# A change to a kernel

A Trainium2 kernel in Tile for eight cores. Each change is traced through the code before it is run; then its result is given, and at the end why.

## The kernel

This version passes the check below. Lines that stand in the diff are not repeated here, as marked.

~~~python
import concourse.bass as bass
import concourse.tile as tile
from concourse import mybir
BF = mybir.dt.bfloat16
HF = mybir.dt.float16
F32 = mybir.dt.float32
AF = mybir.ActivationFunctionType
ALU = mybir.AluOpType
NB = 8
L = 144
NT = NB * L
D = 128
NE = 16
SHIFT = 48.0
def input_shard_spec():
    return {"x": (("core_a", "core_b", "hbm"), None, None, None)}
def kernel(tc, ins, outs):
    nc = tc.nc
    ins = {k: v[:] for k, v in ins.items()}
# ... lines 20 to 62 stand in the diff
        edn = ins["L0_ffn_expert_down"].rearrange("e d f -> (e d) f")
        nc.sync.dma_start_transpose(out=WguT[:, NE], in_=ins["L0_ffn_shared_gate_up"])
        nc.sync.dma_start_transpose(out=WdnT[:, NE], in_=ins["L0_ffn_shared_down"])
# ... lines 66 to 122 stand in the diff
            DVE.tensor_copy(out=wqT[:], in_=pq_[:, 0:3])
            wvb = cp.tile([128, 136], BF, name="wvb")
            DVE.tensor_copy(out=wvb[:, 0:128], in_=pq_[:, 2])
# ... lines 126 to 197 stand in the diff
                    b = pk_ * 4 + j
# ... lines 199 to 322 stand in the diff
            (recv,) = cc.sems
            inc = cc.remote_dma_broadcast_einops(every[:], mine, remote_sem=recv, repeat="R p f -> S p R f")
            cc.wait_inc(recv, inc, acquire=[every[:]])
        ofl = out.rearrange("b n d -> (b n) d")
        for r in range(8):
            nc.sync.dma_start(out=ofl[r * NT:(r + 1) * NT].rearrange("(c p j) d -> p c (j d)", c=3, j=3),
                              in_=every[:, r].rearrange("p (c f) -> p c f", c=3))
~~~

## The check

Each version is built for the chip and then run in the instruction-level simulator with its race detector on. The run must end, and the outputs must be finite and agree with the reference within bounds. A version can fail by a data race, a semaphore race, a deadlock, NaN or inf, wrong values, a read of memory that it has not written, or a refusal by the build. The simulator fills memory that was never written with NaN and refuses most reads of bytes that still belong to an earlier tile. Tile gives a tile its slot at its first write; tiles of one tag take their slots in the order in which the code first writes them, while other ready work may be reordered; a deadlock over slots is found when the kernel is built.

## Change 1, to the kernel above

~~~diff
--- before.py
+++ after.py
@@ -20,43 +20,47 @@
     out = outs[0][:]
     x = ins["x"]
     PE, ACT, DVE, POOL = nc.tensor, nc.scalar, nc.vector, nc.gpsimd
+    def toks(ap, c, j):
+        return ap[:, 384 * c:384 * c + 384].rearrange("p (a j) -> p j a", j=3)[:, j]
     with tc.sbuf_pool(name="const", bufs=1) as cp, \
          tc.sbuf_pool(name="big", bufs=1) as big, \
          tc.sbuf_pool(name="work", bufs=2) as wk, \
          tc.tile_pool(name="dram", bufs=1, space=bass.MemoryType.DRAM) as dr:
+        ACT.preload_act_table_set("natural_log_exp_and_others")
+        ident = cp.tile([128, 128], BF, name="ident")
+        DVE.memset(ident[:], 0.0)
+        POOL.affine_select(out=ident[:], in_=ident[:], pattern=[[-1, 128]], compare_op=ALU.not_equal,
+                           fill=1.0, base=0, channel_multiplier=1)
         Wt = cp.tile([128, 784], BF, name="Wt")
         nc.sync.dma_start(out=Wt[:, 0:768], in_=ins["L0_tok_W"])
-        X = big.tile([128, 4, 11, 208], BF, name="X")
-        order = [0, 2, 1, 3]
-        engs = [nc.sync, nc.scalar]
+        X = big.tile([128, 2, 11, 416], BF, name="X")
+        engs = [ACT, nc.sync, POOL]
         k = 0
         for blk in range(2):
-            for half in range(2):
+            for j in range(4):
                 for c in range(3):
-                    for bb in range(2):
-                        engs[k % 2].dma_start(
-                            out=X[64 * half + 16 * c:64 * half + 16 * c + 16, blk * 2 + bb],
-                            in_=x[blk * 4 + half * 2 + bb, c].rearrange("(pw p1) w -> p1 pw w", p1=16))
-                        k += 1
+                    engs[k % 3].dma_start(
+                        out=X[32 * j + 8 * c:32 * j + 8 * c + 8, blk],
+                        in_=x[blk * 4 + j, c].rearrange("(pw p1h p1l) w -> p1h pw (p1l w)", p1h=8, p1l=2))
+                    k += 1
         wqkv = cp.tile([128, 3, 128], BF, name="wqkv")
+        wd = cp.tile([128, 128], BF, name="wd")
+        wsm = cp.tile([32, 128], BF, name="wsm")
+        vec = cp.tile([4, 128], BF, name="vec")
+        pos = cp.tile([1, L], BF, name="pos")
+        ebias = cp.tile([128, NE], BF, name="ebias")
+        nc.sync.dma_start(out=vec[0:1], in_=ins["L0_tok_b"].unsqueeze(0))
+        nc.sync.dma_start(out=vec[1:2], in_=ins["L0_tok_cls_token"][0])
+        nc.sync.dma_start(out=vec[2:3], in_=ins["L0_attn_bd"].unsqueeze(0))
+        nc.sync.dma_start(out=vec[3:4], in_=ins["L0_attn_bd"].unsqueeze(0))
         for i, n in enumerate(("L0_attn_Wq", "L0_attn_Wk", "L0_attn_Wv")):
-            nc.gpsimd.dma_start(out=wqkv[:, i], in_=ins[n])
-        wsm = cp.tile([32, 128], BF, name="wsm")
-        nc.gpsimd.dma_start(out=wsm[0:8], in_=ins["L0_attn_Wb"])
-        nc.gpsimd.dma_start(out=wsm[8:16], in_=ins["L0_attn_mixing"])
-        nc.gpsimd.dma_start(out=wsm[16:32], in_=ins["L0_ffn_gate_w"])
-        vec = cp.tile([4, 128], BF, name="vec")
-        nc.gpsimd.dma_start(out=vec[0:1], in_=ins["L0_tok_b"].unsqueeze(0))
-        nc.gpsimd.dma_start(out=vec[1:2], in_=ins["L0_tok_cls_token"][0])
-        nc.gpsimd.dma_start(out=vec[2:3], in_=ins["L0_attn_bd"].unsqueeze(0))
-        nc.gpsimd.dma_start(out=vec[3:4], in_=ins["L0_attn_bd"].unsqueeze(0))
-        wd = cp.tile([128, 128], BF, name="wd")
-        nc.gpsimd.dma_start(out=wd[:], in_=ins["L0_attn_Wd"])
-        pos = cp.tile([1, L], BF, name="pos")
-        nc.gpsimd.dma_start(out=pos[:], in_=ins["L0_tok_pos_emb"][0].rearrange("n o -> o n"))
-        ebias = cp.tile([128, NE], BF, name="ebias")
-        nc.gpsimd.dma_start(out=ebias[:], in_=ins["L0_ffn_expert_bias"].unsqueeze(0).partition_broadcast(128)
-                            if False else ins["L0_ffn_expert_bias"].unsqueeze(0).to_broadcast([128, NE]))
+            nc.sync.dma_start(out=wqkv[:, i], in_=ins[n])
+        nc.sync.dma_start(out=wsm[0:8], in_=ins["L0_attn_Wb"])
+        nc.sync.dma_start(out=wsm[8:16], in_=ins["L0_attn_mixing"])
+        nc.sync.dma_start(out=wsm[16:32], in_=ins["L0_ffn_gate_w"])
+        nc.sync.dma_start(out=wd[:], in_=ins["L0_attn_Wd"])
+        nc.sync.dma_start(out=pos[:], in_=ins["L0_tok_pos_emb"][0].rearrange("n o -> o n"))
+        nc.sync.dma_start(out=ebias[:], in_=ins["L0_ffn_expert_bias"].unsqueeze(0).to_broadcast([128, NE]))
         WguT = big.tile([128, NE + 1, 256], BF, name="WguT")
         WdnT = big.tile([128, NE + 1, 128], BF, name="WdnT")
         egu = ins["L0_ffn_expert_gate_up"].rearrange("e f d -> (e f) d")
@@ -66,57 +70,79 @@
         for i in range(4):
             nc.sync.dma_start_transpose(out=WguT[:, 4 * i:4 * i + 4].rearrange("p a b -> p (a b)"), in_=egu[1024 * i:1024 * i + 1024])
             nc.sync.dma_start_transpose(out=WdnT[:, 4 * i:4 * i + 4].rearrange("p a b -> p (a b)"), in_=edn[512 * i:512 * i + 512])
-        ident = cp.tile([128, 128], BF, name="ident")
-        POOL.memset(ident[:], 0.0)
-        POOL.affine_select(out=ident[:], in_=ident[:], pattern=[[-1, 128]], compare_op=ALU.not_equal,
-                           fill=1.0, base=0, channel_multiplier=1)
         IC = cp.tile([128, 2, 128], BF, name="IC")
         POOL.tensor_copy(out=IC[:, 0], in_=ident[:])
         POOL.tensor_scalar(out=IC[:, 1], in0=ident[:], scalar1=-1.0 / 128, scalar2=None, op0=ALU.add)
         ones = cp.tile([128, 128], BF, name="ones")
         POOL.memset(ones[:], 1.0 / 128)
-        one1 = cp.tile([1, 128], BF, name="one1")
+        one1 = cp.tile([1, L], BF, name="one1")
         POOL.memset(one1[:], 1.0)
         cst = cp.tile([128, 2], F32, name="cst")
         POOL.memset(cst[:, 0:1], 1e-5)
         POOL.memset(cst[:, 1:2], -SHIFT)
+        zini = cp.tile([1, 4, 32], BF, name="zini")
+        POOL.memset(zini[:], 1.0)
+        POOL.memset(zini[:, :, 0:8], 0.0)
+        Sel = cp.tile([128, 4, 2, 4, 32], BF, name="Sel")
+        DVE.tensor_copy(out=Sel[:].rearrange("p j g h i -> p j (g h) i"),
+                        in_=ident[:].rearrange("p (j r) -> p j r", j=4)[:, :, 0:8].unsqueeze(3).to_broadcast([128, 4, 8, 32]))
         hT = big.tile([128, NB, L], HF, name="hT")
         hTf = hT[:].rearrange("p b l -> p (b l)")
-        xn = big.tile([128, NT + 16], HF, name="xn")
-        POOL.memset(xn[:, NT:NT + 16], 0.0)
+        xns = []
+        for i in range(2):
+            xns.append(big.tile([128, 592], HF, name="xn%d" % i))
+            POOL.memset(xns[i][:, 576:592], 0.0)
         kT = big.tile([128, NB, L], HF, name="kT")
         krem = big.tile([128, NB, 32], HF, name="krem")
-        POOL.memset(krem[:], 0.0)
-        vw = big.tile([128, NB, 8, 48], HF, name="vw")
-        vwr = big.tile([128, NB, 8, 48], HF, name="vwr")
-        POOL.memset(vwr[:], 0.0)
+        DVE.memset(krem[:].rearrange("p b s -> p (b s)").bitcast(mybir.dt.uint32), 0)
+        vw = big.tile([128, NB, 8, 32], HF, name="vw")
+        vwr = big.tile([128, NB, 8, 32], HF, name="vwr")
+        wz = big.tile([128, NB, 8, 8], HF, name="wz")
+        wzr = big.tile([128, NB, 8, 8], HF, name="wzr")
+        for t in (vw, vwr, wz, wzr):
+            DVE.memset(t[:].rearrange("p b h s -> p (b h s)").bitcast(mybir.dt.uint32), 0)
         ctxn = big.tile([128, 2, NT], HF, name="ctxn")
         x2 = big.tile([128, NT], HF, name="x2")
+        gts = {}
+        gdr = dr.tile([3, NE, 384], HF, name="gdr")
+        wbc = big.tile([128, 3, NE, 384], HF, name="wbc")
         with tc.psum_pool(name="ps", bufs=1) as ps:
-            wdp = cp.tile([128, 8, 32], BF, name="wdp")
-            POOL.memset(wdp[:], 0.0)
-            DVE.tensor_copy(out=wdp[:, :, 0:16], in_=wd[:].rearrange("p (h i) -> p h i", i=16))
-            pv_ = ps.tile([128, 4], BF, name="pv_", tag="mm", bufs=2)
+            def mm(shape, dt=F32):
+                return ps.tile(shape, dt, name="mm", tag="mm", bufs=2)
+            def sp():
+                return ps.tile([128, 2, 512], F32, name="S", tag="S", bufs=2)
+            Wp = cp.tile([128, 32, 128], BF, name="Wp")
+            Wr = cp.tile([128, 32, 4, 32], BF, name="Wr")
+            DVE.memset(Wr[:, :, :, 24:32].rearrange("p s j k -> p (s j) k"), 0.0)
+            wsrc = Wt[:, 0:768].rearrange("d (p1h p1l p2 c) -> d (p1l p2) c p1h", p1h=8, p1l=2, p2=16)
+            for i, (j, fn) in enumerate(((0, DVE.tensor_copy), (1, ACT.copy), (2, POOL.tensor_copy), (3, DVE.tensor_copy))):
+                fn(out=Wr[:, :, j, 0:24].rearrange("d s (c p) -> d s c p", c=3), in_=wsrc)
+            for q in range(4):
+                pw_ = mm([128, 8, 128], BF)
+                for j in range(8):
+                    PE.transpose(pw_[:, j], Wr[:, q * 8 + j].rearrange("p r k -> p (r k)"), ident[:])
+                (DVE.tensor_copy if q % 2 == 0 else ACT.copy)(out=Wp[:, q * 8:q * 8 + 8], in_=pw_[:])
+            vcol = cp.tile([128, 4], F32, name="vcol")
+            pv_ = mm([128, 4], BF)
             PE.transpose(pv_[:, 0:4], vec[:], ident[0:4, 0:4])
-            vcol = cp.tile([128, 4], F32, name="vcol")
             DVE.tensor_copy(out=vcol[:], in_=pv_[:])
-            DVE.tensor_copy(out=wdp[:, 0, 16:17], in_=vcol[:, 2:3])
-            Wp = cp.tile([128, 16, 128], BF, name="Wp")
-            Wr = cp.tile([128, 16, 2, 64], BF, name="Wr")
-            POOL.memset(Wr[:], 0.0)
-            wsrc = Wt[:, 0:768].rearrange("d (p1 p2 c) -> d p2 c p1", p1=16, p2=16)
-            DVE.tensor_copy(out=Wr[:, :, 0, 0:48].rearrange("d p2 (c p1) -> d p2 c p1", c=3), in_=wsrc)
-            ACT.copy(out=Wr[:, :, 1, 0:48].rearrange("d p2 (c p1) -> d p2 c p1", c=3), in_=wsrc)
-            for q in range(2):
-                pw_ = ps.tile([128, 8, 128], BF, name="pw_", tag="mm", bufs=2)
-                for j in range(8):
-                    p2 = q * 8 + j
-                    PE.transpose(pw_[:, j], Wr[:, p2].rearrange("p r k -> p (r k)"), ident[:])
-                (DVE.tensor_copy if q == 0 else ACT.copy)(out=Wp[:, q * 8:q * 8 + 8], in_=pw_[:])
+            DVE.tensor_copy(out=hT[:, :, 0], in_=vcol[:, 1:2].to_broadcast([128, NB]))
+            def embed(blk):
+                st = [sp(), sp()]
+                for s in range(32):
+                    p1l, p2 = s // 16, s % 16
+                    for j in range(4):
+                        rhs = X[32 * j:32 * j + 24, blk].rearrange("p pw (l ph q) -> p l q pw ph", l=2, q=16)[:, p1l, p2]
+                        PE.matmul(st[j // 2][:, j % 2, 0:143], lhsT=Wp[32 * j:32 * j + 24, s], rhs=rhs,
+                                  start=(s == 0), stop=(s == 31), tile_position=(32 * j, 0))
+                for i in range(2):
+                    b0 = blk * 4 + i * 2
+                    ACT.activation(out=hT[:, b0:b0 + 2, 1:L], in_=st[i][:, :, 0:143], func=AF.Identity, bias=vcol[:, 0:1])
+            embed(0)
             wqT = cp.tile([128, 3, 128], BF, name="wqT")
             wsT = cp.tile([128, 32], F32, name="wsT")
             wsTb = cp.tile([128, 32], BF, name="wsTb")
-            pq_ = ps.tile([128, 4, 128], BF, name="pq_", tag="mm", bufs=2)
+            pq_ = mm([128, 4, 128], BF)
             for i in range(3):
                 PE.transpose(pq_[:, i], wqkv[:, i], ident[:])
             PE.transpose(pq_[:, 3, 0:32], wsm[:], ident[0:32, 0:32])
@@ -126,72 +152,61 @@
             DVE.tensor_copy(out=wvb[:, 128:136], in_=pq_[:, 3, 0:8])
             DVE.tensor_copy(out=wsT[:], in_=pq_[:, 3, 0:32])
             DVE.tensor_copy(out=wsTb[:], in_=pq_[:, 3, 0:32])
+            embed(1)
+            wdp = cp.tile([128, 8, 32], BF, name="wdp")
+            POOL.memset(wdp[:], 0.0)
             wdT = cp.tile([128, 2, 2, 128], HF, name="wdT")
-            pd_ = ps.tile([128, 2, 256], F32, name="pd_", tag="mm", bufs=2)
-            for g in range(2):
-                PE.matmul(pd_[:, g], lhsT=wdp[:, 4 * g:4 * g + 4].rearrange("p a b -> p (a b)"),
-                          rhs=IC[:].rearrange("p a b -> p (a b)"), start=True, stop=True)
-            DVE.tensor_copy(out=wdT[:].rearrange("p g c d -> p (g c d)"), in_=pd_[:].rearrange("p g c -> p (g c)"))
-            DVE.tensor_copy(out=hT[:, :, 0], in_=vcol[:, 1:2].to_broadcast([128, NB]))
-            pe_tiles = {}
-            for blk in range(2):
-                for half in range(2):
-                    pe_tiles[half] = ps.tile([128, 2, 143], F32, name="pe%d" % half, tag="S", bufs=2,
-                                             padded_shape=None) if False else ps.tile([128, 512], F32, name="pe%d" % half, tag="emb%d" % half, bufs=1)
-                for p2 in range(16):
-                    for half in range(2):
-                        src = X[64 * half:64 * half + 48, blk * 2:blk * 2 + 2]
-                        rhs = src.rearrange("p b pw (ph p2) -> p p2 b pw ph", p2=16)[:, p2]
-                        rhs = rhs.rearrange("p b pw ph -> p (b pw) ph")
-                        PE.matmul(pe_tiles[half][:, 0:286], lhsT=Wp[64 * half:64 * half + 48, p2], rhs=rhs,
-                                  start=(p2 == 0), stop=(p2 == 15))
-                for half in range(2):
-                    b0 = blk * 4 + half * 2
-                    ACT.activation(out=hT[:, b0:b0 + 2, 1:L], in_=pe_tiles[half][:, 0:286].rearrange("p (b n) -> p b n", b=2),
-                                   func=AF.Identity, bias=vcol[:, 0:1])
+            def wd_prep():
+                POOL.tensor_copy(out=wdp[:, :, 0:16], in_=wd[:].rearrange("p (h i) -> p h i", i=16))
+                POOL.tensor_copy(out=wdp[:, 0, 16:17], in_=vcol[:, 2:3])
+                pd_ = mm([128, 2, 256])
+                for g in range(2):
+                    PE.matmul(pd_[:, g], lhsT=wdp[:, 4 * g:4 * g + 4].rearrange("p a b -> p (a b)"),
+                              rhs=IC[:].rearrange("p a b -> p (a b)"), start=True, stop=True)
+                DVE.tensor_copy(out=wdT[:].rearrange("p g c d -> p (g c d)"), in_=pd_[:].rearrange("p g c -> p (g c)"))
             def layernorm(hc, dst):
                 sq = wk.tile([128, 288], BF, name="sq")
                 ACT.activation(out=sq[:], in_=hc, func=AF.Square)
-                var = ps.tile([128, 288], F32, name="var", tag="mm", bufs=2)
+                var = mm([128, 288])
                 PE.matmul(var[:], lhsT=ones[:], rhs=sq[:], start=True, stop=True)
                 rs = wk.tile([128, 288], F32, name="rs")
                 ACT.activation(out=rs[:], in_=var[:], func=AF.Ln, bias=cst[:, 0:1])
                 ACT.activation(out=rs[:], in_=rs[:], func=AF.Exp, scale=-0.5)
                 DVE.tensor_tensor(out=dst, in0=hc, in1=rs[:], op=ALU.mult)
-            qms = {}
-            for q in range(4):
+            qms, Es, Ers = {}, {}, {}
+            def qkv(q):
                 t0 = q * 288
-                hc = ps.tile([128, 288], F32, name="hc", tag="mm", bufs=2)
+                hc = mm([128, 288])
                 PE.matmul(hc[:], lhsT=IC[:, 1], rhs=hTf[:, t0:t0 + 288], start=True, stop=True)
-                layernorm(hc[:], xn[:, t0:t0 + 288])
-                xq = xn[:, t0:t0 + 288]
-                pk = ps.tile([128, 288], F32, name="pk", tag="mm", bufs=2)
+                xq = xns[q // 2][:, (q % 2) * 288:(q % 2) * 288 + 288]
+                layernorm(hc[:], xq)
+                pk = mm([128, 288])
                 PE.matmul(pk[:], lhsT=wqT[:, 1], rhs=xq, start=True, stop=True)
-                DVE.tensor_copy(out=kT[:, 2 * q:2 * q + 2].rearrange("p b l -> p (b l)"), in_=pk[:])
-                POOL.tensor_copy(out=krem[:, 2 * q:2 * q + 2, 0:16], in_=kT[:, 2 * q:2 * q + 2, 128:144])
-                pq = ps.tile([128, 288], F32, name="pq", tag="mm", bufs=2)
+                pq = mm([128, 288])
                 PE.matmul(pq[:], lhsT=wqT[:, 0], rhs=xq, start=True, stop=True)
                 qs = wk.tile([128, 288], HF, name="qs")
                 DVE.tensor_copy(out=qs[:], in_=pq[:])
+                DVE.tensor_copy(out=kT[:, 2 * q:2 * q + 2].rearrange("p b l -> p (b l)"), in_=pk[:])
+                POOL.tensor_copy(out=krem[:, 2 * q:2 * q + 2, 0:16], in_=kT[:, 2 * q:2 * q + 2, 128:144])
                 qm = wk.tile([128, 8, 288], HF, name="qm", tag="qm", bufs=4)
                 qms[q] = qm
                 for h in range(8):
-                    DVE.tensor_scalar(out=qm[:, h], in0=qs[:], scalar1=wsT[:, 8 + h:9 + h], scalar2=None, op0=ALU.mult)
-                pvt = ps.tile([128, 2, 136], F32, name="pvt", tag="mm", bufs=2)
+                    (POOL if h in (3, 7) else DVE).tensor_scalar(out=qm[:, h], in0=qs[:], scalar1=wsT[:, 8 + h:9 + h], scalar2=None, op0=ALU.mult)
+                pvt = mm([128, 2, 136])
                 for b in range(2):
-                    PE.matmul(pvt[:, b], lhsT=xn[:, t0 + b * L:t0 + b * L + 128], rhs=wvb[:], start=True, stop=True)
+                    PE.matmul(pvt[:, b], lhsT=xq[:, b * L:b * L + 128], rhs=wvb[:], start=True, stop=True)
                 wex = wk.tile([128, 2, 8], F32, name="wex")
                 ACT.activation(out=wex[:], in_=pvt[:, :, 128:136], func=AF.Exp, scale=0.25)
                 for b in range(2):
                     DVE.tensor_tensor(out=vw[:, 2 * q + b, :, 0:16], in0=pvt[:, b, 0:128].rearrange("p (h i) -> p h i", i=16),
                                       in1=wex[:, b].unsqueeze(2).to_broadcast([128, 8, 16]), op=ALU.mult)
-                    POOL.tensor_copy(out=vw[:, 2 * q + b, :, 16:48], in_=wex[:, b].unsqueeze(2).to_broadcast([128, 8, 32]))
-            Ers = {}
-            def rem_pack(pk_):
-                pvr = ps.tile([128, 136], F32, name="pvr", tag="mm", bufs=2)
+                POOL.tensor_copy(out=vw[:, 2 * q:2 * q + 2, :, 16], in_=wex[:])
+                POOL.tensor_copy(out=wz[:, 2 * q:2 * q + 2].rearrange("p b h s -> p b (h s)")[:, :, 0:64:9], in_=wex[:])
+            def v_rem(pk_):
+                pvr = mm([128, 136])
                 for j in range(4):
-                    t = (pk_ * 4 + j) * L + 128
-                    PE.matmul(pvr[32 * j:32 * j + 32], lhsT=xn[:, t:t + 32], rhs=wvb[:], start=True, stop=True)
+                    t = j * L + 128
+                    PE.matmul(pvr[32 * j:32 * j + 32], lhsT=xns[pk_][:, t:t + 32], rhs=wvb[:], start=True, stop=True)
                 wexr = wk.tile([128, 8], F32, name="wexr")
                 ACT.activation(out=wexr[:], in_=pvr[:, 128:136], func=AF.Exp, scale=0.25)
                 for j in range(4):
@@ -199,124 +214,170 @@
                     r = slice(32 * j, 32 * j + 16)
                     DVE.tensor_tensor(out=vwr[r, b, :, 0:16], in0=pvr[r, 0:128].rearrange("p (h i) -> p h i", i=16),
                                       in1=wexr[r].unsqueeze(2).to_broadcast([16, 8, 16]), op=ALU.mult)
-                    DVE.tensor_copy(out=vwr[r, b, :, 16:48], in_=wexr[r].unsqueeze(2).to_broadcast([16, 8, 32]))
+                    POOL.tensor_copy(out=vwr[r, b, :, 16], in_=wexr[r])
+                    POOL.tensor_copy(out=wzr[r, b].rearrange("p h s -> p (h s)")[:, 0:64:9], in_=wexr[r])
+            def expS(dst, S):
+                ACT.activation(out=dst.rearrange("p (a h) l -> p a (h l)", a=2), in_=S[:, :, 0:288],
+                               func=AF.Exp, scale=0.25, bias=cst[:, 1:2])
+            def scores(b):
+                E = wk.tile([128, 8, L], BF, name="E", tag="E", bufs=8)
+                for hg in range(2):
+                    S = sp()
+                    for hh in range(2):
+                        h = hg * 4 + hh * 2
+                        PE.matmul(S[:, hh, 0:288], lhsT=kT[:, b, 0:128],
+                                  rhs=qms[b // 2][:, h:h + 2, (b % 2) * L:(b % 2) * L + L], start=True, stop=True)
+                    expS(E[:, hg * 4:hg * 4 + 4], S)
+                Es[b] = E
+            def scores_rem(pk_):
                 Er = wk.tile([128, 8, L], BF, name="Er", tag="Er", bufs=2)
                 for hg in range(2):
-                    S = ps.tile([128, 2, 512], F32, name="S", tag="S", bufs=2)
+                    S = sp()
                     for hh in range(2):
                         h = hg * 4 + hh * 2
                         for j in range(4):
                             b = pk_ * 4 + j
                             PE.matmul(S[32 * j:32 * j + 32, hh, 0:288], lhsT=krem[:, b],
                                       rhs=qms[b // 2][:, h:h + 2, (b % 2) * L:(b % 2) * L + L], start=True, stop=True)
-                    ACT.activation(out=Er[:, hg * 4:hg * 4 + 4].rearrange("p (a h) l -> p a (h l)", a=2), in_=S[:, :, 0:288],
-                                   func=AF.Exp, scale=0.25, bias=cst[:, 1:2])
+                    expS(Er[:, hg * 4:hg * 4 + 4], S)
                 Ers[pk_] = Er
-            def attend(b):
-                E = wk.tile([128, 8, L], BF, name="E", tag="E", bufs=2)
-                for hg in range(2):
-                    S = ps.tile([128, 2, 512], F32, name="S", tag="S", bufs=2)
-                    for hh in range(2):
-                        h = hg * 4 + hh * 2
-                        PE.matmul(S[:, hh, 0:288], lhsT=kT[:, b, 0:128],
-                                  rhs=qms[b // 2][:, h:h + 2, (b % 2) * L:(b % 2) * L + L], start=True, stop=True)
-                    ACT.activation(out=E[:, hg * 4:hg * 4 + 4].rearrange("p (a h) l -> p a (h l)", a=2), in_=S[:, :, 0:288],
-                                   func=AF.Exp, scale=0.25, bias=cst[:, 1:2])
-                Er = Ers[b // 4]
-                res = []
-                for kind in range(2):
-                    o = ps.tile([128, 2, L], F32, name="o%d" % kind, tag="emb%d" % kind, bufs=1)
+            cx = {}
+            def pv(b):
+                o = ps.tile([128, 2, L], F32, name="o", tag="o", bufs=2)
+                for g in range(2):
+                    for n, (src, vv) in enumerate(((Es[b], vw), (Ers[b // 4], vwr))):
+                        for hh in range(4):
+                            h = 4 * g + hh
+                            PE.matmul(o[32 * hh:32 * hh + 32, g], lhsT=vv[:, b, h], rhs=src[:, h],
+                                      start=(g == 0 and n == 0), stop=(n == 1), tile_position=(0, 32 * hh),
+                                      skip_group_check=True)
+                cx[b] = wk.tile([128, 2, L], F32, name="cx", tag="cx", bufs=4)
+                DVE.tensor_copy(out=cx[b][:], in_=o[:])
+            def zsum(pk_):
+                zc = ps.tile([128, L], F32, name="zc", tag="o", bufs=2)
+                PE.matmul(zc[:], lhsT=zini[:].rearrange("o a b -> o (a b)"), rhs=one1[:], start=True, stop=False, skip_group_check=True)
+                for n in range(2):
+                    for h in range(8):
+                        for j in range(4):
+                            b = pk_ * 4 + j
+                            PE.matmul(zc[32 * j:32 * j + 8], lhsT=(wz if n == 0 else wzr)[:, b, h],
+                                      rhs=(Es[b] if n == 0 else Ers[pk_])[:, h], start=False, stop=(n == 1 and h == 7),
+                                      tile_position=(0, 32 * j), skip_group_check=True)
+                zr = wk.tile([128, L], F32, name="zr")
+                DVE.reciprocal(out=zr[:], in_=zc[:])
+                zh = wk.tile([128, 2, L], BF, name="zh")
+                DVE.tensor_copy(out=zh[:, 0], in_=zr[:])
+                DVE.tensor_tensor(out=zh[:, 1], in0=zr[:], in1=zh[:, 0], op=ALU.subtract)
+                for j in range(4):
+                    b = pk_ * 4 + j
+                    zrep = ps.tile([128, 2, L], F32, name="zrep", tag="o", bufs=2)
                     for g in range(2):
-                        for src, vv in ((E, vw), (Er, vwr)):
-                            for j in range(4):
-                                h = g * 4 + j
-                                PE.matmul(o[32 * j:32 * j + 32, g], lhsT=vv[:, b, h, 16 * kind:16 * kind + 32],
-                                          rhs=src[:, h], start=(src is E), stop=(src is Er),
-                                          tile_position=(0, 32 * j))
-                    res.append(o)
-                rz = wk.tile([128, 2, L], F32, name="rz")
-                DVE.reciprocal(out=rz[:], in_=res[1][:])
-                DVE.tensor_tensor(out=ctxn[:, :, b * L:b * L + L], in0=res[0][:], in1=rz[:], op=ALU.mult)
-            for pk_ in range(2):
-                rem_pack(pk_)
-                for j in range(4):
-                    attend(pk_ * 4 + j)
-            for q in range(4):
+                        for n in range(2):
+                            PE.matmul(zrep[:, g], lhsT=Sel[:, j, g].rearrange("p h i -> p (h i)"), rhs=zh[:, n],
+                                      start=(n == 0), stop=(n == 1))
+                    DVE.tensor_tensor(out=ctxn[:, :, b * L:b * L + L], in0=cx[b][:], in1=zrep[:], op=ALU.mult)
+            def proj(q):
                 t0 = q * 288
-                h2c = ps.tile([128, 288], F32, name="h2c", tag="mm", bufs=2)
+                h2c = mm([128, 288])
                 PE.matmul(h2c[:], lhsT=IC[:, 1], rhs=hTf[:, t0:t0 + 288], start=True, stop=False)
                 for g in range(2):
                     PE.matmul(h2c[:], lhsT=wdT[:, g, 1], rhs=ctxn[:, g, t0:t0 + 288], start=False, stop=(g == 1))
                 layernorm(h2c[:], x2[:, t0:t0 + 288])
-        def toks(ap, i):
-            c, j = i // 3, i % 3
-            return ap[:, 384 * c:384 * c + 384].rearrange("p (a j) -> p j a", j=3)[:, j]
-        gdr = dr.tile([NE, NT], HF, name="gdr")
-        with tc.psum_pool(name="ps2", bufs=1) as ps2:
-            acc = ps2.tile([128, 3, 512], F32, name="acc")
-            first = []
-            for i in range(9):
-                c, j = i // 3, i % 3
-                o = acc[:, c, 128 * j:128 * j + 128]
-                mm = [(toks(hTf, i), IC[:, 0]), (toks(ctxn[:, 0], i), wdT[:, 0, 0]), (toks(ctxn[:, 1], i), wdT[:, 1, 0])]
-                for n, (a, b) in enumerate(mm):
-                    PE.matmul(o, lhsT=a, rhs=b, start=(j == 0 and n == 0), stop=False, skip_group_check=True)
+            def gating(c):
+                lg = mm([128, 3, NE])
+                for j in range(3):
+                    PE.matmul(lg[:, j], lhsT=toks(x2[:], c, j), rhs=wsTb[:, 16:32], start=True, stop=True)
+                aff = wk.tile([128, 3, NE], F32, name="aff")
+                ACT.activation(out=aff[:], in_=lg[:], func=AF.Exp, scale=-1.0)
+                DVE.tensor_scalar(out=aff[:], in0=aff[:], scalar1=1.0, scalar2=None, op0=ALU.add)
+                DVE.reciprocal(out=aff[:], in_=aff[:])
+                sc = wk.tile([128, 3, NE], F32, name="sc")
+                DVE.tensor_tensor(out=sc[:], in0=aff[:], in1=ebias[:].unsqueeze(1).to_broadcast([128, 3, NE]), op=ALU.add)
+                m8 = wk.tile([128, 3, 8], F32, name="m8")
+                for j in range(3):
+                    DVE.max(out=m8[:, j], in_=sc[:, j])
+                DVE.tensor_tensor(out=sc[:], in0=sc[:], in1=m8[:, :, 2:3].to_broadcast([128, 3, NE]), op=ALU.is_ge)
+                DVE.tensor_tensor(out=sc[:], in0=sc[:], in1=aff[:], op=ALU.mult)
+                sm = wk.tile([128, 3], F32, name="sm")
+                DVE.tensor_reduce(out=sm[:], in_=sc[:], axis=mybir.AxisListType.X, op=ALU.add)
+                DVE.tensor_scalar(out=sm[:], in0=sm[:], scalar1=1e-9, scalar2=None, op0=ALU.add)
+                DVE.reciprocal(out=sm[:], in_=sm[:])
+                gt = wk.tile([128, 3, NE], BF, name="gt")
+                DVE.tensor_tensor(out=gt[:], in0=sc[:], in1=sm[:].unsqueeze(2).to_broadcast([128, 3, NE]), op=ALU.mult)
+                gtp = mm([NE, 3, 128], BF)
+                for j in range(3):
+                    PE.transpose(gtp[:, j], gt[:, j], ident[:])
+                gT = wk.tile([NE, 128, 3], HF, name="gT")
+                DVE.tensor_copy(out=gT[:], in_=gtp[:].rearrange("e j p -> e p j"))
+                nc.sync.dma_start(out=gdr[c], in_=gT[:].rearrange("e p j -> e (p j)"))
+                gf = gdr[c].rearrange("e t -> (e t)").unsqueeze(0)
+                for i in range(4):
+                    nc.sync.dma_start(out=wbc[:, c, 4 * i:4 * i + 4].rearrange("p e t -> p (e t)"),
+                                      in_=gf[:, 4 * i * 384:(4 * i + 4) * 384].to_broadcast([128, 4 * 384]))
             posr = cp.tile([1, NB, L], BF, name="posr")
             POOL.tensor_copy(out=posr[:], in_=pos[:].unsqueeze(1).to_broadcast([1, NB, L]))
-            for i in range(9):
-                c, j = i // 3, i % 3
-                PE.matmul(acc[:, c, 128 * j:128 * j + 128], lhsT=toks(posr[:].rearrange("p b l -> p (b l)"), i), rhs=one1[:],
-                          start=False, stop=False, skip_group_check=True)
-            lg = ps2.tile([128, 9, NE], F32, name="lg", tag="lg")
-            for i in range(9):
-                PE.matmul(lg[:, i], lhsT=toks(x2[:], i), rhs=wsTb[:, 16:32], start=True, stop=True)
-            aff = wk.tile([128, 9, NE], F32, name="aff", bufs=1)
-            ACT.activation(out=aff[:], in_=lg[:], func=AF.Exp, scale=-1.0)
-            DVE.tensor_scalar(out=aff[:], in0=aff[:], scalar1=1.0, scalar2=None, op0=ALU.add)
-            DVE.reciprocal(out=aff[:], in_=aff[:])
-            sc = wk.tile([128, 9, NE], F32, name="sc", bufs=1)
-            DVE.tensor_tensor(out=sc[:], in0=aff[:], in1=ebias[:].unsqueeze(1).to_broadcast([128, 9, NE]), op=ALU.add)
-            m8 = wk.tile([128, 9, 8], F32, name="m8", bufs=1)
-            for i in range(9):
-                DVE.max(out=m8[:, i], in_=sc[:, i])
-            DVE.tensor_tensor(out=sc[:], in0=sc[:], in1=m8[:, :, 2:3].to_broadcast([128, 9, NE]), op=ALU.is_ge)
-            DVE.tensor_tensor(out=sc[:], in0=sc[:], in1=aff[:], op=ALU.mult)
-            sm = wk.tile([128, 9], F32, name="sm", bufs=1)
-            DVE.tensor_reduce(out=sm[:], in_=sc[:], axis=mybir.AxisListType.X, op=ALU.add)
-            DVE.tensor_scalar(out=sm[:], in0=sm[:], scalar1=1e-9, scalar2=None, op0=ALU.add)
-            DVE.reciprocal(out=sm[:], in_=sm[:])
-            gt = wk.tile([128, 9, NE], BF, name="gt", bufs=1)
-            DVE.tensor_tensor(out=gt[:], in0=sc[:], in1=sm[:].unsqueeze(2).to_broadcast([128, 9, NE]), op=ALU.mult)
-            gtp = ps2.tile([NE, 3, 3, 128], BF, name="gtp", tag="gu", bufs=2)
-            for i in range(9):
-                PE.transpose(gtp[:, i // 3, i % 3], gt[:, i], ident[:])
-            gT = wk.tile([NE, 3, 128, 3], HF, name="gT", bufs=1)
-            DVE.tensor_copy(out=gT[:], in_=gtp[:].rearrange("e c j p -> e c p j"))
-            nc.sync.dma_start(out=gdr[:], in_=gT[:].rearrange("e c p j -> e (c p j)"))
-            wbc = big.tile([128, NE, NT], HF, name="wbc")
-            for e in range(NE):
-                nc.sync.dma_start(out=wbc[:, e], in_=gdr[e:e + 1, :].to_broadcast([128, NT]))
-            exps = [NE] + list(range(NE))
-            for n, e in enumerate(exps):
-                if e < NE:
-                    xw = wk.tile([128, NT], HF, name="xw", bufs=3)
-                    (POOL if n % 2 else DVE).tensor_tensor(out=xw[:], in0=x2[:], in1=wbc[:, e], op=ALU.mult)
-                else:
-                    xw = x2
-                for c in range(3):
-                    gu = ps2.tile([128, 2, 512], F32, name="gu", tag="gu", bufs=2)
-                    PE.matmul(gu[:, 0, 0:384], lhsT=WguT[:, e, 0:128], rhs=x2[:, 384 * c:384 * c + 384], start=True, stop=True)
-                    PE.matmul(gu[:, 1, 0:384], lhsT=WguT[:, e, 128:256], rhs=xw[:, 384 * c:384 * c + 384], start=True, stop=True)
-                    sg = wk.tile([128, 384], HF, name="sg", bufs=3)
-                    ACT.activation(out=sg[:], in_=gu[:, 0, 0:384], func=AF.Silu)
-                    hd = wk.tile([128, 384], HF, name="hd", bufs=3)
-                    DVE.tensor_tensor(out=hd[:], in0=gu[:, 1, 0:384], in1=sg[:], op=ALU.mult)
+            posf = posr[:].rearrange("p b l -> p (b l)")
+            qkv(0)
+            scores(0)
+            scores(1)
+            qkv(1)
+            v_rem(0)
+            scores(2)
+            scores(3)
+            scores_rem(0)
+            qkv(2)
+            scores(4)
+            scores(5)
+            for b in range(4):
+                pv(b)
+            zsum(0)
+            wd_prep()
+            qkv(3)
+            v_rem(1)
+            scores(6)
+            scores(7)
+            scores_rem(1)
+            proj(0)
+            proj(1)
+            gating(0)
+            for b in range(4, 8):
+                pv(b)
+            zsum(1)
+            proj(2)
+            proj(3)
+            gating(1)
+            gating(2)
+        res = big.tile([128, 3, 3, 128], BF, name="res")
+        with tc.psum_pool(name="ps2", bufs=1, reuse_waits="tile") as ps2:
+            k = 0
+            for c in range(3):
+                cs = slice(384 * c, 384 * c + 384)
+                acc = ps2.tile([128, 3, 128], F32, name="acc", tag="acc", bufs=2)
+                for j in range(3):
+                    mms = [(toks(hTf, c, j), IC[:, 0]), (toks(ctxn[:, 0], c, j), wdT[:, 0, 0]), (toks(ctxn[:, 1], c, j), wdT[:, 1, 0]),
+                           (toks(posf, c, j), one1[:, 0:128])]
+                    for n, (a, b) in enumerate(mms):
+                        PE.matmul(acc[:, j], lhsT=a, rhs=b, start=(j == 0 and n == 0), stop=False, skip_group_check=True)
+                for e in [NE] + list(range(NE)):
+                    if e < NE:
+                        xw = wk.tile([128, 384], HF, name="xw", bufs=4)
+                        (DVE if k % 5 in (1, 3) else POOL).tensor_tensor(out=xw[:], in0=x2[:, cs], in1=wbc[:, c, e], op=ALU.mult)
+                        k += 1
+                        xw = xw[:]
+                    else:
+                        xw = x2[:, cs]
+                    g = ps2.tile([128, 384], F32, name="g", tag="g", bufs=3)
+                    PE.matmul(g[:], lhsT=WguT[:, e, 0:128], rhs=x2[:, cs], start=True, stop=True)
+                    u = ps2.tile([128, 384], F32, name="u", tag="u", bufs=3)
+                    PE.matmul(u[:], lhsT=WguT[:, e, 128:256], rhs=xw, start=True, stop=True)
+                    sg = wk.tile([128, 384], HF, name="sg", bufs=4)
+                    ACT.activation(out=sg[:], in_=g[:], func=AF.Silu)
+                    hd = wk.tile([128, 384], HF, name="hd", bufs=4)
+                    DVE.tensor_tensor(out=hd[:], in0=u[:], in1=sg[:], op=ALU.mult)
                     for j in range(3):
-                        PE.matmul(acc[:, c, 128 * j:128 * j + 128], lhsT=hd[:].rearrange("p (a j) -> p j a", j=3)[:, j],
-                                  rhs=WdnT[:, e], start=False, stop=(n == NE), skip_group_check=True)
-            res = big.tile([128, 3, 3, 128], BF, name="res")
-            for c in range(3):
-                ACT.copy(out=res[:, c].rearrange("p j d -> p (j d)"), in_=acc[:, c, 0:384])
+                        PE.matmul(acc[:, j], lhsT=hd[:].rearrange("p (a j) -> p j a", j=3)[:, j],
+                                  rhs=WdnT[:, e], start=False, stop=(e == NE - 1), skip_group_check=True)
+                ACT.copy(out=res[:, c], in_=acc[:])
         every = big.tile([128, 8, 1152], BF, name="every")
         mine = res[:].rearrange("p c j d -> p (c j d)")
         with tc.collective(replica_groups=[list(range(8))], shared_outs=[every[:]], sems=1) as cc:
~~~

### Trace

1. Hunks in order.
 - Head: `toks(ap, c, j)` moved up; table preload; `ident` built early; X becomes [128,2,11,416], filled from three queues; small weights go to sync; `ebias` is simplified.
 - Constants: `one1` [1,144], `zini`, `Sel`, two `xns` [128,592], `vw`/`vwr` narrowed to 32, new `wz`/`wzr`, early `gdr` and `wbc`.
 - PSUM pool `ps`: tags mm (2), S (2 tiles of two banks), o (2).
 - Embedding: 32 steps over four row groups; `Wr`/`Wp` grow.
 - Attention: `qkv`, `v_rem`, `scores`, `scores_rem`, `pv`, `zsum`, with the denominator on its own path.
 - Gating per c; FFN per c with tags acc (2), g (3), u (3); `res` is made before `ps2`.

2. Patch layout. x[b,c] has 176 = 11·16 rows of 208 = 13·16. "(pw p1h p1l) w -> p1h pw (p1l w)" puts row 16pw+2·p1h+p1l at partition 32j+8c+p1h, column 208·p1l+w; p1l and w merge (208·2 = 416). The rhs "(l ph q)" with l=2, ph=13, q=16 indexed by [p1l, p2] gives [24,11,13] = 143 columns. `wsrc` splits p1 as p1h·2+p1l and makes s = 16·p1l+p2, with k = 8c+p1h. For s=0, 17 and 31, `s // 16, s % 16` gives (0,0), (1,1), (1,15), matching both operands.

3. Are bytes of X or Wr read unwritten? X partitions 32j+24..31 are never filled, and the rhs stops at `32 * j + 24`. All of Wr is transposed: k 0..23 come from the four copies, and 24..31 from `DVE.memset(Wr[:, :, :, 24:32]...`. Both are closed.

4. Do row tiles collide in PSUM? Row group j writes `st[j // 2][:, j % 2, 0:143]`; a second index steps 512 fp32, one bank. Four groups hold four banks, so two row tiles never share one. Each bank starts at s=0 and stops at s=31. ACT evacuates batches blk*4+2i and +1, matching j. embed(1) takes the same two S slots after those reads.

5. PSUM space: mm 2 + S 4 + o 2 = 8 banks. The largest mm tiles, [128,8,128] BF and [128,2,256] F32, are 2048 bytes each. In `ps2`: 2+3+3 = 8, with acc at 1536 bytes.

6. Slot cycles? In `qkv`, hc and var hold both mm slots; Ln frees var and the final multiply frees hc; then pk, pq; qs and kT copies free them for pvt. No mm tile waits on a third. E has 8 buffers for 8 batches, qm 4 for 4, Er 2 for 2. cx has 4: pv(4) reuses cx[0], whose reader stands in `zsum(0)`, earlier in code. zc is released by the reciprocal before two zreps are needed. No cycle appears.

7. Data order in the schedule. scores(2), scores(3) follow qkv(1); scores_rem(0) follows v_rem(0), with krem 0..3 written by qkv(0), qkv(1). The last v_rem read is t = 3·144+128 = 560 to 592, ending in the zeroed 576:592; other j read 16 tokens of the next image, finite, and only 16 rows per quadrant are kept. proj(0), proj(1) cover images 0..3, gating(0) tokens 0..383 of 576; gating(1) ends at 767, gating(2) at 1151, both after proj(3).

8. `pv` flags: `start=(g == 0 and n == 0)`. For each hh the start clears the bank in quadrant hh. g=0, n=1 adds. g=1, n=0 finds clear bits and overwrites, n=1 adds. The Trainium skill's PSUM page gives this idiom for disjoint columns, with groups in different quadrants independent. vw column 16 holds wex, 17..31 zero; only `wdp[:, 0, 16:17]` is nonzero beyond 16, so column 16 after division is 1 and carries bd.

9. Denominator. `0:64:9` visits 0,9,...,63, eight elements: the diagonal of [8,8]. Row 32j+h of zc therefore sums head h of image pk_*4+j. The K=1 matmul starts the whole tile with 0 in rows 0..7 and 1 in rows 8..31 of each quadrant; later matmuls use start=False over set bits. Does 1/0 arise? Rows 8..31 stay 1, and rows 0..7 are positive sums, by estimate with a reciprocal inside BF range. `zh` splits hi and lo, so precision survives. Sel[p,j,g,h,i] = ident[p, 32j+4g+h], so zrep row 32h+i is 1/Z of head 4g+h, the placement `pv` uses. zrep's g=1 start clears bits after g=0 has finished.

10. NaN sources: vwr, wzr, krem memset whole through uint32 views (2048, 512 and 256 halves, all even). Er rows for padding are exp(-48), finite, multiplied by zeros.

11. Engine legality. The POOL operands wex, wexr, wd, vcol, qs, x2, wbc are SBUF. The DVE multiply `in0=cx[b][:], in1=zrep[:]` has one PSUM input. Do the loads moved from gpsimd to sync need a cast? HWDGE cannot cast by the skill's DMA page. Wt and X already went through sync into BF, and the transposes need 2-byte data; the dtypes of `L0_ffn_expert_bias` and the other moved inputs are not printed, so this stays a small open risk. `preload_act_table_set` and `reuse_waits="tile"` are arguments whose behaviour is not shown.

12. Gating: gT[e,p,j] flattens to token 3p+j, as `toks` picks. gdr[c] is [16,384]; the flat slice 4i·384 of 1536 fills wbc[:, c, 4i:4i+4]. Every wbc plane is written before its FFN read.

13. FFN: acc starts only at j=0, n=0; j=1,2 overwrite clear bits; K=1 position uses `one1[:, 0:128]`. Last e is 15, matching `stop=(e == NE - 1)`. Could j=1 run before the start? Both write one bank of one tile, `acc`, where two TensorE instructions get queue order from Tile; j=0 precedes in code, and PE completes matmuls in order.

14. SBUF bytes per partition. big: X 18304, WguT 8704, WdnT 4352, wbc 36864, every 18432, others 26944 = 113600. const 28520. work about 65112 (qm and E 18432 each). Total 207232 against about 212,800: about 5,500 spare, over 5 KiB; it fits.

15. Weighing: no fault is found. The riskiest new access is the shared-bank accumulation in `zsum` and `pv`, closed by the full-tile `start=True` of zini and by the one start per quadrant. Residual doubts are the unseen builder arguments, input dtypes and the SBUF margin. The forecast is that the version will pass.

Verdict before the run: it passes the check (chance of passing: 79 in 100).

### Result

The version passed the check.

## Why change 1 passed

A near version produced NaN or inf:

~~~text
concourse.bass_interp.WorkerFailure: Worker process crashed during simulation: 1 (exit code 1), 2 (exit code 1), 3 (exit code 1), 4 (exit code 1), 5 (exit code 1), 6 (exit code 1), 7 (exit code 1), 8 (exit code 1)
Worker 1 raised bass_rust.NonfiniteError: mm_211 has 32768 nan elements, 25%
(The other workers' errors are in this exception's `raised`, and on stderr.)
~~~

From that version to this one:

~~~diff
--- before.py
+++ after.py
@@ -89,6 +89,8 @@
         hT = big.tile([128, NB, L], HF, name="hT")
         hTf = hT[:].rearrange("p b l -> p (b l)")
-        xn = big.tile([128, NT + 16], HF, name="xn")
-        POOL.memset(xn[:, NT:NT + 16], 0.0)
+        xns = []
+        for i in range(2):
+            xns.append(big.tile([128, 592], HF, name="xn%d" % i))
+            POOL.memset(xns[i][:, 576:592], 0.0)
         kT = big.tile([128, NB, L], HF, name="kT")
         krem = big.tile([128, NB, 32], HF, name="krem")
@@ -112,4 +114,5 @@
             Wp = cp.tile([128, 32, 128], BF, name="Wp")
             Wr = cp.tile([128, 32, 4, 32], BF, name="Wr")
+            DVE.memset(Wr[:, :, :, 24:32].rearrange("p s j k -> p (s j) k"), 0.0)
             wsrc = Wt[:, 0:768].rearrange("d (p1h p1l p2 c) -> d (p1l p2) c p1h", p1h=8, p1l=2, p2=16)
             for i, (j, fn) in enumerate(((0, DVE.tensor_copy), (1, ACT.copy), (2, POOL.tensor_copy), (3, DVE.tensor_copy))):
@@ -176,6 +179,6 @@
                 hc = mm([128, 288])
                 PE.matmul(hc[:], lhsT=IC[:, 1], rhs=hTf[:, t0:t0 + 288], start=True, stop=True)
-                layernorm(hc[:], xn[:, t0:t0 + 288])
-                xq = xn[:, t0:t0 + 288]
+                xq = xns[q // 2][:, (q % 2) * 288:(q % 2) * 288 + 288]
+                layernorm(hc[:], xq)
                 pk = mm([128, 288])
                 PE.matmul(pk[:], lhsT=wqT[:, 1], rhs=xq, start=True, stop=True)
@@ -192,5 +195,5 @@
                 pvt = mm([128, 2, 136])
                 for b in range(2):
-                    PE.matmul(pvt[:, b], lhsT=xn[:, t0 + b * L:t0 + b * L + 128], rhs=wvb[:], start=True, stop=True)
+                    PE.matmul(pvt[:, b], lhsT=xq[:, b * L:b * L + 128], rhs=wvb[:], start=True, stop=True)
                 wex = wk.tile([128, 2, 8], F32, name="wex")
                 ACT.activation(out=wex[:], in_=pvt[:, :, 128:136], func=AF.Exp, scale=0.25)
@@ -203,6 +206,6 @@
                 pvr = mm([128, 136])
                 for j in range(4):
-                    t = (pk_ * 4 + j) * L + 128
-                    PE.matmul(pvr[32 * j:32 * j + 32], lhsT=xn[:, t:t + 32], rhs=wvb[:], start=True, stop=True)
+                    t = j * L + 128
+                    PE.matmul(pvr[32 * j:32 * j + 32], lhsT=xns[pk_][:, t:t + 32], rhs=wvb[:], start=True, stop=True)
                 wexr = wk.tile([128, 8], F32, name="wexr")
                 ACT.activation(out=wexr[:], in_=pvr[:, 128:136], func=AF.Exp, scale=0.25)
~~~

The place where the near version broke is the weight transpose. `Wr` is [128, 32, 4, 32], and the four copies write only `Wr[:, :, j, 0:24]`, while each `PE.transpose` takes all 128 columns `Wr[:, q * 8 + j]`. Columns 24 to 31 of each group get a value only from `DVE.memset(Wr[:, :, :, 24:32].rearrange("p s j k -> p (s j) k"), 0.0)`. The old kernel cleared everything with `POOL.memset(Wr[:], 0.0)`.

The near version lacks the memset. It also keeps one `xn`, where `v_rem(0)` reads tokens 576 to 591, which `qkv(2)` writes only later in the code; the split into `xns` removes that second unwritten read, but the message does not name it. The message says `mm_211 has 32768 nan elements, 25%`, so the tile has 131072 elements. Among the tiles from `mm`, only `pw_`, [128, 8, 128], has that size. Eight unwritten columns of every 32 become eight partitions of every 32 in `pw_`: 32 partitions of 1024 elements, 32768. The tile is thus fixed by arithmetic; which of the four trips of `q` it was is not named.

The deciding rule is the check's: memory never written holds NaN, and a NaN that a copy reads from a tile on the way stops the run. `embed` reads only `Wp[32 * j:32 * j + 24, s]`, so by the code those partitions never reach an output; what the missing memset would do on a chip was not tried.

The trace in hindsight. The forecast was right. Step 3 decided it: it asked whether all of `Wr` is written before the transpose and closed that with the memset of 24..31, the line the near run shows to be needed. Step 7 closed the other unwritten read of the near version, with the zeroed 576:592 of `xns`. The space sum recounts to 113600 + 28520 + 65112 = 207232 bytes, leaving about 5,500. Step 11 left the dtypes of the loads moved to sync and the unseen call `preload_act_table_set` and argument `reuse_waits="tile"` open; the pass settles that the build accepts them. Step 9's size of the sums rested on an estimate. Step 15 named `zsum` and `pv` as the riskiest access; the near run failed at the transpose instead.

To carry over. When a change replaces a whole-tile memset by writes to part of the tile, compare the columns written with the columns a transpose reads, including padding that no later matmul uses.
